# A change to a kernel

A Trainium2 kernel in raw Bass. Each change is traced through the code before it is run; then its result is given, and at the end why.

## The inputs

The reference program's inputs, by name, type and shape:

~~~text
x: float32 [2, 512, 1024]
ctx_4096: float32 [2, 1024, 1024]
L0_xattn_x1_scale: float32 [1]
L0_xattn_x1_zp: float32 [1]
L0_xattn_x2_scale: float32 [1]
L0_xattn_x2_zp: float32 [1]
L0_ffn_w1: int32 [22016, 64]
L0_ffn_s1: float32 [44032]
L0_ffn_w2: int32 [22016, 64]
L0_ffn_s2: float32 [44032]
L0_ffn_w3: int32 [22016, 64]
L0_ffn_s3: float32 [44032]
~~~

## The kernel

This version passes the check below. Parts that the changes do not touch are left out, as marked.

~~~python
from contextlib import ExitStack
import concourse.bass as bass
from concourse import mybir
P = 128
Q = 32
NQ = P // Q
D = 1024
ROWS = 1024
NB = 2
TT = ROWS // P
TPB = TT // NB
HALF = 512
GROUP = 64
HID = 2752
NG = HID // GROUP
SLOTS = 11
PER_Q = 10
PAIRS = 5
KC = D // P
HB = HID // Q
UB = (D // 2) // Q
EPS = 1e-5
CENTER = 128.0
ROUND = float(2 ** 23)
X_SCALE = float(2 ** 10)
W_SCALE = float(2 ** 10)
H_SHIFT = 13
# ... lines 28 to 32 left out
I32 = mybir.dt.int32
AX = mybir.AxisListType
RABS = bass.bass_isa.ReduceOp.absmax
def build(nc, x, ctx_in, s_x1, z_x1, s_x2, z_x2, w1, s1, w2, s2, w3, s3, out):
# ... lines 37 to 39 left out
    w13_rows = [w.rearrange("(h j) c -> h (j c)", j=8) for w in (w1, w3)]
# ... lines 41 to 43 left out
    with ExitStack() as es:
        def sb(name, shape, dt):
            return es.enter_context(nc.sbuf_tensor(name, shape, dt))
        def sem(name):
            return es.enter_context(nc.semaphore(name))
        x2 = sb("x2", [P, TT, D], F32)
        xT = sb("xT", [P, 2, KC, ROWS], F16)
        w13T = sb("w13T", [P, 2, 2, 2, KC, 256], F16)
        w2T = sb("w2T", [P, 2, 2, 2, 2, HALF], F16)
        ctxq = w2T[:, :, :, :, :, :].rearrange("p a b c d n -> p (a b c d n)").bitcast(BF16) \
            .rearrange("p (k n) -> p k n", k=KC)
        hT = sb("hT", [P, 2, 2, 2, ROWS], F16)
        raw13 = sb("raw13", [P, 2, 2, NQ, 2, GROUP], I32)
        land = sb("land", [P, 4, D], F32)
        raw2 = land[:, 0:3, :].bitcast(I32)
        raw2e = raw2[:, 0, :].rearrange("p (b c) -> p b c", c=GROUP)
        raw2o = raw2[:, 1:3, :].rearrange("p t n -> p (t n)").rearrange("p (b i c) -> p b i c", i=2, c=GROUP)
        w4 = sb("w4", [P, 2, D], I32)
        wt = sb("wt", [P, 2, D], F32)
        hbuf = sb("hbuf", [P, 2, HALF], F32)
        vbuf = sb("vbuf", [P, 2, D], F32)
        aq = sb("aq", [P, 2, D], BF16)
        aT = sb("aT", [P, KC, HALF], BF16)
        ccol = sb("ccol", [P, 2, HALF], F32)
        s13n = hT[:, 0, 0, :, :].rearrange("p e n -> p (e n)").bitcast(F32)[:, 0:2 * HB * 4] \
            .rearrange("p (m b g) -> p m b g", m=2, g=4)
        s13 = sb("s13", [P, 2, SLOTS, 2, NQ, 4], F32)
        s2t = sb("s2t", [P, UB, 53], F32)
        s2l = sb("s2l", [P, UB, 44], F32)
        ident = sb("ident", [P, P], F32)
        identb = sb("identb", [P, P], BF16)
        ones = sb("ones", [P, P], BF16)
        cst = sb("cst", [P, 16], F32)
# ... lines 77 to 79 left out
        lnA = sb("lnA", [P, NB, TPB], F32)
        lnB = sb("lnB", [P, NB, TPB], F32)
        ln2A = sb("ln2A", [P, NB, TPB], F32)
        rsum = sb("rsum", [P, NB, TPB], F32)
        rterm = sb("rterm", [P, NB, TPB], F32)
        smax = sb("smax", [P, 4], F32)
        gmax = sb("gmax", [P, 4], F32)
        sinv = sb("sinv", [P, 4], F32)
        sc = sb("sc", [P, 8], F32)
        ps = es.enter_context(nc.psum_tensor("ps", [P, 8, HALF], F32))
        S1, Z1, S2, Z2, R1, R2, D1, D2, S12, CS, CB, RS, TMP = range(13)
        def c(i):
            return cst[:, i:i + 1]
        CW1, CW3, CW2, SA, SH, SO = range(6)
        def k(i):
            return sc[:, i:i + 1]
        cst_in = sem("cst_in")
# ... lines 97 to 99 left out
        s2_in = sem("s2_in")
        raw13_in = [sem("raw1_in"), sem("raw3_in")]
        raw2_in = sem("raw2_in")
        zeroed = sem("zeroed")
        consts = sem("consts")
        s13_sorted = sem("s13_sorted")
        vchain = sem("vchain")
        cst_ok = sem("cst_ok")
# ... lines 108 to 123 stand in the diff
        s1_done = sem("s1_done")
        ccol_ok = sem("ccol_ok")
        s1_read = sem("s1_read")
        x2_ok = sem("x2_ok")
# ... lines 128 to 130 left out
        xT_lo = sem("xT_lo")
        unpacked = sem("unpacked")
        weighed = sem("weighed")
# ... lines 134 to 139 stand in the diff
        h_hi = sem("h_hi")
        h_lo = sem("h_lo")
        f2_done = sem("f2_done")
# ... lines 143 to 146 left out
            return 4 + 12 * v
        def piece_down(v):
            return 8 + 12 * v
# ... lines 150 to 170 stand in the diff
                    p0 = Q * a
                    even = bass.AP(w2.tensor, (5 * a + v) * GROUP, [[NG * GROUP, Q], [Q * NG * GROUP, UB], [1, GROUP]])
                    odd = bass.AP(w2.tensor, (5 * a + 21 + v) * GROUP,
                                  [[NG * GROUP, Q], [Q * NG * GROUP, UB], [1, 2 * GROUP]])
                    sp.dma_start(raw2e[p0:p0 + Q], even).then_inc(raw2_in, 16)
                    sp.dma_start(raw2o[p0:p0 + Q].rearrange("p b i c -> p b (i c)"), odd).then_inc(raw2_in, 16)
            def load_ctx(n):
                if n >= 4:
                    sp.wait_ge(ctx_rounded, n - 3)
# ... lines 180 to 204 stand in the diff
            with sp.Fori(1, PAIRS) as v:
                for m in range(2):
                    sp.wait_ge(unpacked, 12 * v - 8 + 2 * m + 2)
                    load_up(m, (2 * v * GROUP, PER_Q * GROUP, NQ))
                sp.wait_ge(unpacked, 12 * v)
                load_down(v)
                for m in range(2):
                    sp.wait_ge(unpacked, 12 * v + 2 * m + 2)
                    load_up(m, ((2 * v + 1) * GROUP, PER_Q * GROUP, NQ))
            for m in range(2):
                sp.wait_ge(unpacked, piece_up_odd(PAIRS - 1) + 2 * m + 2)
                load_up(m, (PAIRS * 2 * NQ * GROUP, GROUP, 3))
            sp.wait_ge(unpacked, piece_down(PAIRS - 1) + 4)
            for a in range(3):
                p0 = Q * a
                for row, dst in (((40 + a) // 2, raw2e[p0:p0 + Q]), ((40 + a + NG) // 2, raw2o[p0:p0 + Q, :, 0, :])):
                    sp.dma_start(dst, w2_pairs[:, :, row, :]).then_inc(raw2_in, 16)
            for t in range(TT):
                sp.wait_ge(f2_added, 16 * PAIRS + 2 * t + 2)
                sp.dma_start(out_rows[:, t, :], x2[:, t, :]).then_inc(out_done, 16)
            sp.wait_ge(out_done, 16 * TT)
        @block.gpsimd
        def _(pool):
            nc.gpsimd.memset(ident[:, :], 0.0).then_inc(zeroed, 1)
            nc.gpsimd.memset(identb[:, :], 0.0).then_inc(zeroed, 1)
            nc.gpsimd.memset(s13[:, :, SLOTS - 1, :, :, :], 0.0).then_inc(zeroed, 1)
            nc.gpsimd.memset(ones[:, :], 1.0).then_inc(consts, 1)
            pool.wait_ge(zeroed, 3)
# ... lines 233 to 255 stand in the diff
                act.wait_ge(var_ok, n + 1)
                nc.scalar.activation(rst[:, :], mv[:, :, 1], ACT.Sqrt).then_inc(std_ok, 1)
            def scale_x(b):
                act.wait_ge(ln1_ok, b + 1)
                for i in range(TPB):
# ... lines 261 to 292 stand in the diff
                    n = 2 * TPB * b + j
                    tt, cc = TPB * b + j // 2, 4 * (j % 2)
                    act.wait_ge(xT_psum, n + 1)
                    nc.scalar.copy(xT[:, 0, cc:cc + 4, P * tt:P * tt + P],
                                   ps[:, 6 + j % 2, :].rearrange("p (k t) -> p k t", k=4)).then_inc(xT_hi, 1)
# ... lines 298 to 311 stand in the diff
                act.wait_ge(h_ok, pos + 1)
                nc.scalar.copy(hT[:, 0, sp_, e, HALF * th:HALF * th + HALF], hbuf[:, e, :]).then_inc(h_hi, 1)
            act.wait_ge(cst_ok, 1)
            std(0)
# ... lines 316 to 346 stand in the diff
            down_hi(10, 1, P)
            silu(5, 1, 0, 1)
            act.wait_ge(f1_done, 6)
            up_hi(12, 0, 0)
            silu(6, 0, 1, 1)
            up_hi(14, 0, 1)
# ... lines 353 to 376 left out
        def _(dve):
            links = [0]
            def link(ins):
                links[0] += 1
                ins.then_inc(vchain, 1)
                dve.wait_ge(vchain, links[0])
            def mean_var(b, again):
                for i in range(TPB):
                    t = TPB * b + i
                    if again:
                        dve.wait_ge(x2_ok, 8 * b + 4 + i + 1)
                    else:
                        dve.wait_ge(x_in[t], 16)
                    for h in range(2):
                        ins = nc.vector.bn_stats(stats[:, i, h, :], x2[:, t, HALF * h:HALF * h + HALF])
                    link(ins)
                    ins = nc.vector.bn_aggr(mv[:, i, :], stats[:, i, :, :].rearrange("p h s -> p (h s)"))
                link(ins)
                nc.vector.tensor_scalar_add(mv[:, :, 1], mv[:, :, 1], EPS).then_inc(var_ok, 1)
            def norm_for_quant(b):
                dve.wait_ge(std_ok, 2 * b + 1)
                link(nc.vector.reciprocal(rst[:, :], rst[:, :]))
                link(nc.vector.tensor_scalar(lnA[:, b, :], rst[:, :], c(R1), None, ALU.mult))
                link(nc.vector.tensor_tensor(lnB[:, b, :], mv[:, :, 0], lnA[:, b, :], ALU.mult))
                nc.vector.tensor_scalar(lnB[:, b, :], lnB[:, b, :], -1.0, c(Z1), ALU.mult, ALU.add).then_inc(ln1_ok, 1)
# ... lines 402 to 437 stand in the diff
                link(nc.vector.tensor_scalar(ln2A[:, b, :], rst[:, :], X_SCALE, None, ALU.mult))
                for i in range(TPB + 1):
                    n = TPB * b + i
                    if i < TPB:
                        if i >= 2:
                            dve.wait_ge(xT_psum, 2 * (n - 1))
                        nc.vector.tensor_scalar(vbuf[:, n % 2, :].rearrange("p (f a r) -> p a f r", f=8, a=NQ),
                                                x2[:, n, :].rearrange("p (a f r) -> p a f r", a=NQ, f=8), mv[:, i, 0:1],
                                                ln2A[:, b, i:i + 1], ALU.subtract, ALU.mult).then_inc(xn_ok, 1)
                    if i:
                        for j in range(2):
                            tt, cc = n - 1, 4 * j
                            dve.wait_ge(xT_hi, 2 * tt + j + 1)
                            nc.vector.tensor_tensor(xT[:, 1, cc:cc + 4, P * tt:P * tt + P],
                                                    ps[:, 6 + j, :].rearrange("p (k t) -> p k t", k=4),
                                                    xT[:, 0, cc:cc + 4, P * tt:P * tt + P],
                                                    ALU.subtract).then_inc(xT_lo, 1)
            def unpack(dst, src, nib, piece=None):
                if nib == 0:
                    ins = nc.vector.tensor_scalar(dst, src, 4, None, ALU.arith_shift_right)
# ... lines 458 to 464 stand in the diff
                           nib).then_inc(unpacked, 1)
                for nib in range(2):
                    dve.wait_ge(unpacked, first + nib + 1)
                    v4 = w4[:, nib, :].rearrange("p (g c) -> p g c", c=GROUP)
                    sv = s13[:, m, bass.ds(s, 1), :, :, :].rearrange("p s e a (j n) -> p (s e a j) n", n=2)[:, :, nib:nib + 1]
                    nc.vector.tensor_tensor(v4.bitcast(F32), v4, sv.to_broadcast([P, 16, GROUP]),
# ... lines 471 to 485 stand in the diff
                    v4 = w4[0:np_, par, :].rearrange("p (b c) -> p b c", c=GROUP)
                    nc.vector.tensor_tensor(v4.bitcast(F32), v4, scale_of(par).to_broadcast([np_, UB, GROUP]),
                                            ALU.mult).then_inc(weighed, 1)
                for par in range(2):
                    dve.wait_ge(weighed, first + par + 1)
                    src = w4[0:np_, par, :].bitcast(F32).rearrange("p (b e r) -> p e b r", b=UB, e=2)
                    nc.vector.transpose(wt[0:np_, par, :].rearrange("p (e b r) -> p e b r", e=2, b=UB),
# ... lines 493 to 501 stand in the diff
                    src = ((raw2e[:, :, :], 0), (raw2o[:, :, 0, :], 1))
                else:
                    src = ((raw2e[:, :, :], 1), (raw2o[:, :, 1, :], 0))
                for par, (packed, nib) in enumerate(src):
                    unpack(w4[:, par, :].rearrange("p (b c) -> p b c", c=GROUP), packed, nib).then_inc(unpacked, 1)
                down_rest(first, sp_, P, lambda par: s2t[:, :, bass.ds(2 * v + (NG * par + sp_), 1)])
            def hidden(pos, e, sp_, th):
                dve.wait_ge(silu_ok, pos + 1)
                nc.vector.scalar_tensor_tensor(hbuf[:, e, :], ps[:, 2 * e + 1, :], k(SH), hbuf[:, e, :],
                                               ALU.mult, ALU.mult).then_inc(h_ok, 1)
                dve.wait_ge(h_hi, pos + 1)
                cols = slice(HALF * th, HALF * th + HALF)
                nc.vector.tensor_tensor(hT[:, 1, sp_, e, cols], hbuf[:, e, :], hT[:, 0, sp_, e, cols],
                                        ALU.subtract).then_inc(h_lo, 1)
            def add_down(base):
                for j in range(16):
                    dve.wait_ge(f2_done, base + j + 1)
                    dst = x2[:, j // 2, j % 2:D:2]
                    nc.vector.scalar_tensor_tensor(dst, ps[:, 4 + j % 4, :], k(SO), dst,
                                                   ALU.mult, ALU.add).then_inc(f2_added, 1)
            dve.wait_ge(cst_in, 64)
            link(nc.vector.reciprocal(c(R1), c(S1)))
            link(nc.vector.reciprocal(c(R2), c(S2)))
            link(nc.vector.tensor_scalar(c(D1), c(Z1), -1.0, CENTER, ALU.mult, ALU.add))
            link(nc.vector.tensor_scalar(c(D2), c(Z2), -1.0, CENTER, ALU.mult, ALU.add))
            link(nc.vector.tensor_tensor(c(S12), c(S1), c(S2), ALU.mult))
# ... lines 528 to 588 stand in the diff
            hidden(5, 1, 0, 1)
            up_weights(12, 2, 0, 0, 384)
            hidden(6, 0, 1, 1)
            up_weights(14, 2, 0, 1, 384)
            hidden(7, 1, 1, 1)
# ... lines 594 to 611 left out
            for par, src in enumerate((raw2e, raw2o[:, :, 0, :])):
                for a in range(3):
                    nib = (40 + a + NG * par) % 2
                    p0 = Q * a
                    ins = unpack(w4[p0:p0 + Q, par, :].rearrange("p (b c) -> p b c", c=GROUP), src[p0:p0 + Q], nib)
                ins.then_inc(unpacked, 1)
# ... lines 618 to 622 left out
        def _(pe):
            def turn_a(b):
                for i in range(TPB):
                    n = TPB * b + i
                    pe.wait_ge(x_rounded, n + 1)
                    if i >= 2:
                        pe.wait_ge(aT_ok, n - 1)
                    elif b:
                        pe.wait_ge(xT_lo, 2 * TPB * b)
                    bank = ps[:, 6 + n % 2, :].bitcast(BF16)
                    for kk in range(KC):
# ... lines 634 to 651 stand in the diff
                    if o == 1:
                        pe.wait_ge(ccol_ok, 2 * b + 1)
# ... lines 654 to 660 stand in the diff
                    n = TPB * b + i
                    pe.wait_ge(xn_ok, n + 1)
                    for j in range(2):
# ... lines 664 to 666 left out
                        else:
                            pe.wait_ge(xT_lo, m - 1)
                        for f in range(4):
                            at = P * (4 * (f // 2) + 2 * j + f % 2)
                            ins = nc.tensor.transpose(ps[:, 6 + j, P * f:P * f + P], vbuf[:, n % 2, at:at + P],
                                                      ident[:, :])
                        ins.then_inc(xT_psum, 1)
            def up(e, sp_, th):
                for m in range(2):
                    for kk in range(KC):
                        for wp, xp in ((0, 0), (0, 1), (1, 0)):
                            ins = nc.tensor.matmul(ps[:, 2 * e + m, :], w13T[:, sp_, m, wp, kk, P * e:P * e + P],
                                                   xT[:, xp, kk, HALF * th:HALF * th + HALF],
                                                   start=(kk == 0 and wp == 0 and xp == 0), stop=(kk == KC - 1 and wp == 1))
                ins.then_inc(f1_done, 1)
            def down_part(j, sp_, first, last):
                t, par = j // 2, j % 2
                for e in range(2):
                    for hp, wp in ((0, 0), (0, 1), (1, 0)):
                        ins = nc.tensor.matmul(ps[:, 4 + j % 4, :], hT[:, hp, sp_, e, P * t:P * t + P],
                                               w2T[:, sp_, wp, e, par, :],
                                               start=(first and e == 0 and hp == 0 and wp == 0),
# ... lines 689 to 695 stand in the diff
                pe.wait_ge(h_lo, f1_base)
                for j in range(4):
                    down_part(j, 1, False, True).then_inc(f2_done, 1)
                for j in range(4, 16):
                    pe.wait_ge(f2_added, base + j - 3)
                    down_part(j, 0, True, False)
                    down_part(j, 1, False, True).then_inc(f2_done, 1)
            pe.wait_ge(consts, 3)
# ... lines 704 to 742 stand in the diff
                    pe.wait_ge(h_lo, 8 * PAIRS + 2 + j // 4)
                down_part(j, 0, True, True).then_inc(f2_done, 1)
# ... lines 745 to 760 left out
~~~

## The check

Each version is built for the chip and then run in the instruction-level simulator with its race detector on. The run must end, and the outputs must be finite and agree with the reference within bounds. A version can fail by a data race, a semaphore race, a deadlock, NaN or inf, wrong values, a read of memory that it has not written, or a refusal by the build. The simulator fills memory that was never written with NaN and refuses most reads of bytes that still belong to an earlier tile. The race detector takes semaphore waits and drains, with what follows from them, as order. Queue order serves between TensorE's matmuls and transposes, except in the row-tile case below; on another engine it does not order a compute instruction's write after an earlier compute instruction's read, whatever the distance. It also counts as data races, when nothing orders them, two engines on one PSUM bank and 32-partition quadrant, reads included; two matmuls from different row tiles of one tiling mode into one bank and quadrant; and two Pool instructions in which different Q7 cores both read or both write the same 16 partitions, the cores being counted from each operand's start partition. A wait on an engine's compute instruction covers its earlier compute instructions. Most reads of SBUF or PSUM bytes last written under another tensor's name are refused, padding included.

## Change 1, to the kernel above

~~~diff
--- before.py
+++ after.py
@@ -108,16 +108,16 @@
         smax_ok = sem("smax_ok")
         gmax_ok = sem("gmax_ok")
         sc_ok = sem("sc_ok")
+        s2_scaled = sem("s2_scaled")
         var_ok = sem("var_ok")
         std_ok = sem("std_ok")
         ln1_ok = sem("ln1_ok")
         x_scaled = sem("x_scaled")
-        x_clamped = sem("x_clamped")
         x_rounded = sem("x_rounded")
-        rsum_ok = sem("rsum_ok")
         rterm_ok = sem("rterm_ok")
         ctx_scaled = sem("ctx_scaled")
-        ctx_clamped = sem("ctx_clamped")
+        ctx_whole = sem("ctx_whole")
+        x_whole = sem("x_whole")
         ctx_rounded = sem("ctx_rounded")
         aT_psum = sem("aT_psum")
         aT_ok = sem("aT_ok")
@@ -134,6 +134,7 @@
         turned = sem("turned")
         w_hi = sem("w_hi")
         w_lo = sem("w_lo")
+        w_lo_pool = sem("w_lo_pool")
         f1_done = sem("f1_done")
         silu_ok = sem("silu_ok")
         h_ok = sem("h_ok")
@@ -150,21 +151,19 @@
         def piece_up_even(v):
             return 12 + 12 * v
         LAST_DOWN = 4 + 12 * PAIRS
-        def s1_bank(h, o):
-            return (5 * h + o) % 6
+        def s1_bank(b, h, o):
+            return (5 * h + o + 2 * b) % 6
         @block.sync
         def _(sp):
-            for i, a in enumerate((s_x1, z_x1, s_x2, z_x2)):
-                sp.dma_start(cst[:, i:i + 1], a.partition_broadcast(P)).then_inc(cst_in, 16)
             def load_x(t):
                 sp.dma_start(x2[:, t, :], x_rows[:, t, :]).then_inc(x_in[t], 16)
             def load_up(m, first):
-                for aq_ in range(NQ):
+                for quad in range(NQ):
+                    row, step, n = first
                     for e in range(2):
-                        lo, step, n = first
-                        src = bass.AP(w13_rows[m].tensor, (lo + Q * e) * 512 + 128 * aq_,
+                        src = bass.AP(w13_rows[m].tensor, (row + Q * e) * 512 + 128 * quad,
                                       [[512, Q], [step * 512, n], [1, 128]])
-                        sp.dma_start(raw13[Q * aq_:Q * aq_ + Q, m, e, 0:n, :, :].rearrange("p a j c -> p a (j c)"),
+                        sp.dma_start(raw13[Q * quad:Q * quad + Q, m, e, 0:n, :, :].rearrange("p a j c -> p a (j c)"),
                                      src).then_inc(raw13_in[m], 16)
             def load_down(v):
                 for a in range(NQ):
@@ -180,25 +179,31 @@
                 sp.dma_start(land[:, n % 4, :], ctx_rows[:, n, :]).then_inc(ctx_in_s[n % 4], 16)
             for t in range(TPB):
                 load_x(t)
+            for i, a in enumerate((s_x1, z_x1, s_x2, z_x2)):
+                sp.dma_start(cst[:, i:i + 1], a.partition_broadcast(P)).then_inc(cst_in, 16)
             for n in range(4):
                 load_ctx(n)
-            load_up(0, (0, PER_Q * GROUP, NQ))
-            load_up(1, (0, PER_Q * GROUP, NQ))
             for m in range(2):
                 for a in range(NQ):
                     sp.dma_start(s13n[Q * a:Q * a + Q, m, :, :], s13_rows[m][:, :, 4 * a:4 * a + 4]).then_inc(s13_in, 16)
+            load_ctx(4)
+            load_up(0, (0, PER_Q * GROUP, NQ))
+            load_ctx(5)
+            load_up(1, (0, PER_Q * GROUP, NQ))
+            load_ctx(6)
+            load_ctx(7)
             for a in range(NQ):
                 sp.dma_start(s2t[Q * a:Q * a + Q, :, :], s2_pairs[:, :, PER_Q * a:PER_Q * a + 53]).then_inc(s2_in, 16)
             for a in range(3):
                 sp.dma_start(s2l[Q * a:Q * a + Q, :, :], s2_pairs[:, :, 40 + a:84 + a]).then_inc(s2_in, 16)
-            for n in range(4, KC):
-                load_ctx(n)
             for t in range(TPB, TT):
                 load_x(t)
+            for n in range(KC, KC + 4):
+                load_ctx(n)
             for m in range(2):
                 sp.wait_ge(unpacked, 2 * m + 2)
                 load_up(m, (GROUP, PER_Q * GROUP, NQ))
-            for n in range(KC, 2 * KC):
+            for n in range(KC + 4, 2 * KC):
                 load_ctx(n)
             sp.wait_ge(ctx_rounded, 2 * KC)
             load_down(0)
@@ -233,23 +238,15 @@
             for t in (ident, identb):
                 nc.gpsimd.affine_select(out=t[:, :], in_=t[:, :], compare_op=ALU.not_equal, fill=1.0, base=0,
                                         pattern=[[-1, P]], channel_multiplier=1).then_inc(consts, 1)
-            def clamp_x(b):
-                for i in range(TPB):
-                    n = TPB * b + i
-                    pool.wait_ge(x_scaled, n + 1)
-                    nc.gpsimd.tensor_scalar(vbuf[:, n % 2, :], vbuf[:, n % 2, :], 255.0, 0.0,
-                                            ALU.min, ALU.max).then_inc(x_clamped, 1)
-            def clamp_ctx(b):
-                for n in range(KC * b, KC * b + KC):
-                    pool.wait_ge(ctx_scaled, n + 1)
-                    nc.gpsimd.tensor_scalar(land[:, n % 4, :], land[:, n % 4, :], 255.0, 0.0,
-                                            ALU.min, ALU.max).then_inc(ctx_clamped, 1)
-            clamp_x(0)
-            clamp_ctx(0)
-            pool.wait_ge(smax_ok, 1)
-            nc.gpsimd.partition_all_reduce(gmax[:, :], smax[:, :], P, RABS).then_inc(gmax_ok, 1)
-            clamp_x(1)
-            clamp_ctx(1)
+            pool.wait_ge(smax_ok, 2)
+            nc.gpsimd.partition_all_reduce(gmax[:, 0:2], smax[:, 0:2], P, RABS).then_inc(gmax_ok, 1)
+            pool.wait_ge(smax_ok, 3)
+            nc.gpsimd.partition_all_reduce(gmax[:, 2:3], smax[:, 2:3], P, RABS).then_inc(gmax_ok, 1)
+            for q in range(8):
+                sp_, m, nib = q // 4, (q // 2) % 2, q % 2
+                part = w13T[:, sp_, m, :, 4 * nib:4 * nib + 4, :].rearrange("p h k n -> p h (k n)")
+                pool.wait_ge(w_hi, q + 1)
+                nc.gpsimd.tensor_tensor(part[:, 1, :], wt[:, nib, :], part[:, 0, :], ALU.subtract).then_inc(w_lo_pool, 1)
         @block.scalar
         def _(act):
             def std(n):
@@ -261,32 +258,23 @@
                     n = TPB * b + i
                     if n >= 2:
                         act.wait_ge(x_rounded, n - 1)
-                    nc.scalar.activation(vbuf[:, n % 2, :], x2[:, n, :], ACT.Identity, scale=lnA[:, b, i:i + 1],
+                    nc.scalar.activation(vbuf[:, n % 2, :], x2[:, n, :], ACT.Relu, scale=lnA[:, b, i:i + 1],
                                          bias=lnB[:, b, i:i + 1]).then_inc(x_scaled, 1)
             def scale_ctx(b):
                 for n in range(KC * b, KC * b + KC):
                     act.wait_ge(ctx_in_s[n % 4], 16 * (n // 4 + 1))
-                    nc.scalar.activation(land[:, n % 4, :], land[:, n % 4, :], ACT.Identity, scale=c(R2),
+                    nc.scalar.activation(land[:, n % 4, :], land[:, n % 4, :], ACT.Relu, scale=c(R2),
                                          bias=c(Z2)).then_inc(ctx_scaled, 1)
             def copy_aT(b, i):
                 n = TPB * b + i
                 act.wait_ge(aT_psum, n + 1)
                 nc.scalar.copy(aT[:, :, P * i:P * i + P],
                                ps[:, 6 + n % 2, :].bitcast(BF16).rearrange("p (k t) -> p k t", k=KC)).then_inc(aT_ok, 1)
-            def row_sum(b, i):
-                n = TPB * b + i
-                act.wait_ge(x_rounded, n + 1)
-                if n:
-                    act.wait_ge(rsum_ok, n)
-                nc.scalar.activation(junk(b), aq[:, n % 2, :], ACT.Identity,
-                                     accum_out=rsum[:, b, i:i + 1]).then_inc(rsum_ok, 1)
-            def junk(b):
-                return hT[:, 1, 1, 1, :]
             def col_sum(b, h):
                 act.wait_ge(s1_done, 10 * b + 5 * h + 1)
                 if b:
                     act.wait_ge(x2_ok, 4 * (2 * b + h - 1))
-                nc.scalar.activation(ccol[:, h, :], ps[:, s1_bank(h, 0), :], ACT.Identity, scale=c(CS),
+                nc.scalar.activation(ccol[:, h, :], ps[:, s1_bank(b, h, 0), :], ACT.Identity, scale=c(CS),
                                      bias=c(CB)).then_inc(ccol_ok, 1)
             def turn_x_hi(b):
                 for j in range(2 * TPB):
@@ -298,14 +286,13 @@
             def up_hi(first, sp_, m):
                 for nib in range(2):
                     act.wait_ge(turned, first + nib + 1)
-                    nc.scalar.activation(w13T[:, sp_, m, 0, 4 * nib:4 * nib + 4, :].rearrange("p k n -> p (k n)"),
-                                         wt[:, nib, :], ACT.Identity, scale=k(CW1 + m)).then_inc(w_hi, 1)
+                    nc.scalar.copy(w13T[:, sp_, m, 0, 4 * nib:4 * nib + 4, :].rearrange("p k n -> p (k n)"),
+                                   wt[:, nib, :]).then_inc(w_hi, 1)
             def down_hi(first, sp_, np_):
                 for par in range(2):
                     act.wait_ge(turned, first + par + 1)
-                    nc.scalar.activation(w2T[0:np_, sp_, 0, :, par, :],
-                                         wt[0:np_, par, :].rearrange("p (e n) -> p e n", e=2), ACT.Identity,
-                                         scale=sc[0:np_, CW2:CW2 + 1]).then_inc(w_hi, 1)
+                    nc.scalar.copy(w2T[0:np_, sp_, 0, :, par, :],
+                                   wt[0:np_, par, :].rearrange("p (e n) -> p e n", e=2)).then_inc(w_hi, 1)
             def silu(pos, e, sp_, th):
                 act.wait_ge(f1_done, pos + 1)
                 nc.scalar.activation(hbuf[:, e, :], ps[:, 2 * e, :], ACT.Silu, scale=k(SA)).then_inc(silu_ok, 1)
@@ -316,31 +303,30 @@
             scale_x(0)
             for i in range(TPB):
                 copy_aT(0, i)
-                row_sum(0, i)
             scale_ctx(0)
-            act.wait_ge(sc_ok, 1)
+            col_sum(0, 0)
             up_hi(0, 0, 0)
+            col_sum(0, 1)
             up_hi(2, 0, 1)
-            for h in range(2):
-                col_sum(0, h)
             std(1)
             turn_x_hi(0)
-            up_hi(4, 1, 0)
-            silu(0, 0, 0, 0)
-            up_hi(6, 1, 1)
-            silu(1, 1, 0, 0)
             std(2)
             scale_x(1)
-            for i in range(TPB):
+            copy_aT(1, 0)
+            act.wait_ge(sc_ok, 1)
+            silu(0, 0, 0, 0)
+            for i in range(1, TPB):
                 copy_aT(1, i)
-                row_sum(1, i)
             scale_ctx(1)
+            silu(1, 1, 0, 0)
+            col_sum(1, 0)
+            up_hi(4, 1, 0)
+            col_sum(1, 1)
+            up_hi(6, 1, 1)
+            std(3)
+            turn_x_hi(1)
             silu(2, 0, 1, 0)
             silu(3, 1, 1, 0)
-            for h in range(2):
-                col_sum(1, h)
-            std(3)
-            turn_x_hi(1)
             act.wait_ge(s1_done, 20)
             down_hi(8, 0, P)
             silu(4, 0, 0, 1)
@@ -402,36 +388,41 @@
             def round_x(b):
                 for i in range(TPB):
                     n = TPB * b + i
-                    dve.wait_ge(x_clamped, n + 1)
+                    dve.wait_ge(x_scaled, n + 1)
+                    nc.vector.tensor_scalar(vbuf[:, n % 2, :], vbuf[:, n % 2, :], 255.0, ROUND,
+                                            ALU.min, ALU.add).then_inc(x_whole, 1)
                     if n >= 2:
                         dve.wait_ge(aT_psum, n - 1)
-                        dve.wait_ge(rsum_ok, n - 1)
-                    nc.vector.tensor_scalar(aq[:, n % 2, :], vbuf[:, n % 2, :], ROUND, ROUND + CENTER,
-                                            ALU.add, ALU.subtract).then_inc(x_rounded, 1)
+                    dve.wait_ge(x_whole, n + 1)
+                    nc.vector.tensor_scalar(aq[:, n % 2, :], vbuf[:, n % 2, :], ROUND + CENTER, None,
+                                            ALU.subtract, ALU.add,
+                                            accum_out=rsum[:, b, i:i + 1]).then_inc(x_rounded, 1)
             def round_ctx(b):
                 if b:
                     dve.wait_ge(s1_done, 10)
                 for n in range(KC * b, KC * b + KC):
-                    dve.wait_ge(ctx_clamped, n + 1)
-                    nc.vector.tensor_scalar(ctxq[:, n % KC, :], land[:, n % 4, :], ROUND, ROUND + CENTER,
-                                            ALU.add, ALU.subtract).then_inc(ctx_rounded, 1)
+                    dve.wait_ge(ctx_scaled, n + 1)
+                    nc.vector.tensor_scalar(land[:, n % 4, :], land[:, n % 4, :], 255.0, ROUND,
+                                            ALU.min, ALU.add).then_inc(ctx_whole, 1)
+                    dve.wait_ge(ctx_whole, n + 1)
+                    nc.vector.tensor_scalar(ctxq[:, n % KC, :], land[:, n % 4, :], ROUND + CENTER, None,
+                                            ALU.subtract).then_inc(ctx_rounded, 1)
             def row_terms(b):
-                dve.wait_ge(rsum_ok, TPB * (b + 1))
+                dve.wait_ge(x_rounded, TPB * (b + 1))
                 nc.vector.tensor_scalar(rterm[:, b, :], rsum[:, b, :], c(RS), None, ALU.mult).then_inc(rterm_ok, 1)
-            def residual(b):
-                for h in range(2):
-                    dve.wait_ge(ccol_ok, 2 * b + h + 1)
-                    for i in range(TPB):
-                        t = TPB * b + i
-                        n = 8 * b + 4 * h + i
-                        dve.wait_ge(s1_done, 10 * b + 5 * h + i + 2)
-                        cols = x2[:, t, HALF * h:HALF * h + HALF]
-                        nc.vector.scalar_tensor_tensor(cols, ps[:, s1_bank(h, i + 1), :], c(S12), cols,
-                                                       ALU.mult, ALU.add).then_inc(s1_read, 1)
-                        dve.wait_ge(s1_read, n + 1)
-                        dve.wait_ge(rterm_ok, b + 1)
-                        nc.vector.scalar_tensor_tensor(cols, cols, rterm[:, b, i:i + 1], ccol[:, h, :],
-                                                       ALU.add, ALU.add).then_inc(x2_ok, 1)
+            def residual_half(b, h):
+                for i in range(TPB):
+                    dve.wait_ge(s1_done, 10 * b + 5 * h + i + 2)
+                    cols = x2[:, TPB * b + i, HALF * h:HALF * h + HALF]
+                    nc.vector.scalar_tensor_tensor(cols, ps[:, s1_bank(b, h, i + 1), :], c(S12), cols,
+                                                   ALU.mult, ALU.add).then_inc(s1_read, 1)
+                dve.wait_ge(ccol_ok, 2 * b + h + 1)
+                dve.wait_ge(rterm_ok, b + 1)
+                for i in range(TPB):
+                    dve.wait_ge(s1_read, 8 * b + 4 * h + i + 1)
+                    cols = x2[:, TPB * b + i, HALF * h:HALF * h + HALF]
+                    nc.vector.scalar_tensor_tensor(cols, cols, rterm[:, b, i:i + 1], ccol[:, h, :],
+                                                   ALU.add, ALU.add).then_inc(x2_ok, 1)
             def norm_and_turn(b):
                 dve.wait_ge(std_ok, 2 * b + 2)
                 link(nc.vector.reciprocal(rst[:, :], rst[:, :]))
@@ -458,7 +449,7 @@
                 else:
                     ins = nc.vector.tensor_scalar(dst, src, 28, 28, ALU.logical_shift_left, ALU.arith_shift_right)
                 return ins
-            def up_weights(first, s, sp_, m, loads):
+            def up_weights(first, s, sp_, m, loads, own_low=True):
                 dve.wait_ge(raw13_in[m], loads)
                 for nib in range(2):
                     unpack(w4[:, nib, :], raw13[:, m, :, :, :, :].rearrange("p e a j c -> p (e a j c)"),
@@ -471,15 +462,18 @@
                                             ALU.mult).then_inc(weighed, 1)
                 for nib in range(2):
                     dve.wait_ge(weighed, first + nib + 1)
+                    if not own_low and first:
+                        dve.wait_ge(w_lo_pool, first + nib - 1)
                     src = w4[:, nib, :].bitcast(F32).rearrange("p (b f r) -> p f b r", b=8, f=4)
                     nc.vector.transpose(wt[:, nib, :].rearrange("p (f b r) -> p f b r", f=4, b=8),
                                         src).then_inc(turned, 1)
-                for nib in range(2):
-                    dve.wait_ge(w_hi, first + nib + 1)
-                    nc.vector.scalar_tensor_tensor(
-                        w13T[:, sp_, m, 1, 4 * nib:4 * nib + 4, :].rearrange("p k n -> p (k n)"), wt[:, nib, :],
-                        k(CW1 + m), w13T[:, sp_, m, 0, 4 * nib:4 * nib + 4, :].rearrange("p k n -> p (k n)"),
-                        ALU.mult, ALU.subtract).then_inc(w_lo, 1)
+                if own_low:
+                    for nib in range(2):
+                        dve.wait_ge(w_hi, first + nib + 1)
+                        nc.vector.tensor_tensor(
+                            w13T[:, sp_, m, 1, 4 * nib:4 * nib + 4, :].rearrange("p k n -> p (k n)"), wt[:, nib, :],
+                            w13T[:, sp_, m, 0, 4 * nib:4 * nib + 4, :].rearrange("p k n -> p (k n)"),
+                            ALU.subtract).then_inc(w_lo, 1)
             def down_rest(first, sp_, np_, scale_of):
                 for par in range(2):
                     dve.wait_ge(unpacked, first + par + 1)
@@ -493,9 +487,9 @@
                                         src).then_inc(turned, 1)
                 for par in range(2):
                     dve.wait_ge(w_hi, first + par + 1)
-                    nc.vector.scalar_tensor_tensor(
+                    nc.vector.tensor_tensor(
                         w2T[0:np_, sp_, 1, :, par, :], wt[0:np_, par, :].rearrange("p (e n) -> p e n", e=2),
-                        sc[0:np_, CW2:CW2 + 1], w2T[0:np_, sp_, 0, :, par, :], ALU.mult, ALU.subtract).then_inc(w_lo, 1)
+                        w2T[0:np_, sp_, 0, :, par, :], ALU.subtract).then_inc(w_lo, 1)
             def down_weights(first, v, sp_):
                 dve.wait_ge(raw2_in, 128 * v + 128)
                 if sp_ == 0:
@@ -528,61 +522,77 @@
             link(nc.vector.tensor_tensor(c(CS), c(S12), c(D1), ALU.mult))
             link(nc.vector.tensor_tensor(c(RS), c(S12), c(D2), ALU.mult))
             nc.vector.tensor_scalar(c(CB), c(RS), c(D1), float(D), ALU.mult, ALU.mult).then_inc(cst_ok, 1)
+            def powers(lo, hi):
+                g, r = gmax[:, lo:hi], sinv[:, lo:hi]
+                link(nc.vector.tensor_scalar(g, g, float(2.0 ** -40), None, ALU.max))
+                link(nc.vector.tensor_scalar(g.bitcast(I32), g.bitcast(I32), 0x7F800000, None, ALU.bitwise_and))
+                link(nc.vector.reciprocal(r, g))
+                link(nc.vector.tensor_scalar(sc[:, CW1 + lo:CW1 + hi], r, W_SCALE, None, ALU.mult))
+            def down_scales():
+                dve.wait_ge(s2_in, 112)
+                link(nc.vector.memset(smax[:, 3:4], 0.0))
+                nc.vector.tensor_reduce(smax[:, 2:3], s2t[:, :, :].rearrange("p b g -> p (b g)"), AX.X,
+                                        ALU.max, apply_absolute_value=True)
+                link(nc.vector.tensor_reduce(smax[0:3 * Q, 3:4], s2l[0:3 * Q, :, :].rearrange("p b g -> p (b g)"),
+                                             AX.X, ALU.max, apply_absolute_value=True))
+                nc.vector.tensor_tensor(smax[:, 2:3], smax[:, 2:3], smax[:, 3:4], ALU.max).then_inc(smax_ok, 1)
+                dve.wait_ge(gmax_ok, 2)
+                powers(2, 3)
+                nc.vector.tensor_scalar(s2t[:, :, :], s2t[:, :, :], k(CW2), None, ALU.mult)
+                nc.vector.tensor_scalar(s2l[0:3 * Q, :, :], s2l[0:3 * Q, :, :], sc[0:3 * Q, CW2:CW2 + 1], None,
+                                        ALU.mult).then_inc(s2_scaled, 1)
+                link(nc.vector.tensor_scalar(k(SA), gmax[:, 0:1], 1.0 / (X_SCALE * W_SCALE), None, ALU.mult))
+                link(nc.vector.tensor_scalar(k(SH), sinv[:, 0:1], 1.0 / (X_SCALE * W_SCALE * 2 ** H_SHIFT), None,
+                                             ALU.mult))
+                link(nc.vector.tensor_tensor(k(SO), gmax[:, 0:1], gmax[:, 1:2], ALU.mult))
+                nc.vector.tensor_scalar(k(SO), k(SO), gmax[:, 2:3], float(2 ** H_SHIFT) / W_SCALE,
+                                        ALU.mult, ALU.mult).then_inc(sc_ok, 1)
             mean_var(0, False)
             norm_for_quant(0)
             round_x(0)
             row_terms(0)
             dve.wait_ge(s13_in, 128)
-            dve.wait_ge(zeroed, 3)
             for m in range(2):
-                nc.vector.tensor_copy(
+                nc.vector.tensor_reduce(smax[:, m:m + 1], s13n[:, m, :, :].rearrange("p b g -> p (b g)"), AX.X,
+                                        ALU.max, apply_absolute_value=True).then_inc(smax_ok, 1)
+            dve.wait_ge(gmax_ok, 1)
+            powers(0, 2)
+            for m in range(2):
+                nc.vector.tensor_scalar(
                     s13[:, m, 0:2 * PAIRS, :, :, :].rearrange("p s e a g -> p a (s e) g"),
-                    s13n[:, m, 0:80, :].rearrange("p (a s) g -> p a s g", a=NQ)).then_inc(s13_sorted, 1)
-                nc.vector.tensor_copy(
+                    s13n[:, m, 0:80, :].rearrange("p (a s) g -> p a s g", a=NQ), k(CW1 + m), None,
+                    ALU.mult).then_inc(s13_sorted, 1)
+                dve.wait_ge(zeroed, 3)
+                nc.vector.tensor_scalar(
                     s13[:, m, 2 * PAIRS, :, 0:3, :].rearrange("p e a g -> p a e g"),
-                    s13n[:, m, 80:86, :].rearrange("p (a e) g -> p a e g", a=3)).then_inc(s13_sorted, 1)
-                nc.vector.tensor_reduce(smax[:, m:m + 1], s13n[:, m, :, :].rearrange("p b g -> p (b g)"), AX.X,
-                                        ALU.max, apply_absolute_value=True)
-            dve.wait_ge(s2_in, 112)
-            link(nc.vector.memset(smax[:, 3:4], 0.0))
-            nc.vector.tensor_reduce(smax[:, 2:3], s2t[:, :, :].rearrange("p b g -> p (b g)"), AX.X,
-                                    ALU.max, apply_absolute_value=True)
-            link(nc.vector.tensor_reduce(smax[0:3 * Q, 3:4], s2l[0:3 * Q, :, :].rearrange("p b g -> p (b g)"), AX.X,
-                                         ALU.max, apply_absolute_value=True))
-            nc.vector.tensor_tensor(smax[:, 2:3], smax[:, 2:3], smax[:, 3:4], ALU.max).then_inc(smax_ok, 1)
+                    s13n[:, m, 80:86, :].rearrange("p (a e) g -> p a e g", a=3), k(CW1 + m), None,
+                    ALU.mult).then_inc(s13_sorted, 1)
             round_ctx(0)
-            dve.wait_ge(gmax_ok, 1)
-            link(nc.vector.tensor_scalar(gmax[:, :], gmax[:, :], float(2.0 ** -40), None, ALU.max))
-            link(nc.vector.tensor_scalar(gmax[:, :].bitcast(I32), gmax[:, :].bitcast(I32), 0x7F800000, None,
-                                         ALU.bitwise_and))
-            link(nc.vector.reciprocal(sinv[:, :], gmax[:, :]))
-            link(nc.vector.tensor_scalar(sc[:, CW1:CW2 + 1], sinv[:, 0:3], W_SCALE, None, ALU.mult))
-            link(nc.vector.tensor_scalar(k(SA), gmax[:, 0:1], 1.0 / (X_SCALE * W_SCALE), None, ALU.mult))
-            link(nc.vector.tensor_scalar(k(SH), sinv[:, 0:1], 1.0 / (X_SCALE * W_SCALE * 2 ** H_SHIFT), None, ALU.mult))
-            link(nc.vector.tensor_tensor(k(SO), gmax[:, 0:1], gmax[:, 1:2], ALU.mult))
-            nc.vector.tensor_scalar(k(SO), k(SO), gmax[:, 2:3], float(2 ** H_SHIFT) / W_SCALE,
-                                    ALU.mult, ALU.mult).then_inc(sc_ok, 1)
             dve.wait_ge(s13_sorted, 4)
-            dve.wait_ge(sc_ok, 1)
-            up_weights(0, 0, 0, 0, 128)
-            up_weights(2, 0, 0, 1, 128)
-            residual(0)
+            residual_half(0, 0)
+            up_weights(0, 0, 0, 0, 128, False)
+            residual_half(0, 1)
+            up_weights(2, 0, 0, 1, 128, False)
             mean_var(0, True)
             norm_and_turn(0)
-            up_weights(4, 1, 1, 0, 256)
-            hidden(0, 0, 0, 0)
-            up_weights(6, 1, 1, 1, 256)
-            hidden(1, 1, 0, 0)
+            down_scales()
             mean_var(1, False)
             norm_for_quant(1)
             round_x(1)
             row_terms(1)
+            hidden(0, 0, 0, 0)
             round_ctx(1)
+            hidden(1, 1, 0, 0)
+            up_weights(4, 1, 1, 0, 256, False)
+            residual_half(1, 0)
+            up_weights(6, 1, 1, 1, 256, False)
+            residual_half(1, 1)
+            mean_var(1, True)
+            norm_and_turn(1)
             hidden(2, 0, 1, 0)
             hidden(3, 1, 1, 0)
-            residual(1)
-            mean_var(1, True)
-            norm_and_turn(1)
+            dve.wait_ge(s2_scaled, 1)
+            dve.wait_ge(w_lo_pool, 8)
             down_weights(8, 0, 0)
             hidden(4, 0, 0, 1)
             down_weights(10, 0, 1)
@@ -634,18 +644,18 @@
                         ins = nc.tensor.transpose(bank[:, P * kk:P * kk + P], aq[:, n % 2, P * kk:P * kk + P],
                                                   identb[:, :])
                     ins.then_inc(aT_psum, 1)
-            def product_tile(h, o, kk):
+            def product_tile(b, h, o, kk):
                 w = ones[:, :] if o == 0 else aT[:, kk, P * (o - 1):P * o]
-                return nc.tensor.matmul(ps[:, s1_bank(h, o), :], w, ctxq[:, kk, HALF * h:HALF * h + HALF],
+                return nc.tensor.matmul(ps[:, s1_bank(b, h, o), :], w, ctxq[:, kk, HALF * h:HALF * h + HALF],
                                         start=(kk == 0), stop=(kk == KC - 1))
             def product(b):
                 pe.wait_ge(aT_ok, TPB * (b + 1))
                 if b:
-                    pe.wait_ge(h_ok, 4)
+                    pe.wait_ge(h_ok, 2)
                 for kk in range(KC):
                     pe.wait_ge(ctx_rounded, KC * b + kk + 1)
                     for o in range(5):
-                        ins = product_tile(0, o, kk)
+                        ins = product_tile(b, 0, o, kk)
                         if kk == KC - 1:
                             ins.then_inc(s1_done, 1)
                 for o in range(5):
@@ -654,7 +664,7 @@
                     if o >= 2:
                         pe.wait_ge(s1_read, 8 * b + o - 1)
                     for kk in range(KC):
-                        ins = product_tile(1, o, kk)
+                        ins = product_tile(b, 1, o, kk)
                     ins.then_inc(s1_done, 1)
             def turn_x(b):
                 for i in range(TPB):
@@ -689,7 +699,7 @@
                                                stop=(last and e == 1 and hp == 1))
                 return ins
             def down(base, f1_base, w_ready):
-                pe.wait_ge(w_lo, w_ready)
+                pe.wait_ge(w_lo, w_ready - 8)
                 pe.wait_ge(h_lo, f1_base - 1)
                 for j in range(4):
                     down_part(j, 0, True, False)
@@ -704,39 +714,39 @@
             turn_a(0)
             product(0)
             turn_x(0)
+            pe.wait_ge(xT_lo, 2 * TPB)
             pe.wait_ge(s1_read, 8)
-            pe.wait_ge(xT_lo, 2 * TPB)
-            pe.wait_ge(w_lo, 4)
+            pe.wait_ge(w_lo_pool, 4)
             up(0, 0, 0)
             up(1, 0, 0)
-            pe.wait_ge(w_lo, 8)
-            for e in range(2):
-                pe.wait_ge(h_ok, e + 1)
-                up(e, 1, 0)
             turn_a(1)
             product(1)
+            pe.wait_ge(s1_read, 12)
+            pe.wait_ge(ccol_ok, 4)
+            pe.wait_ge(w_lo_pool, 8)
+            up(0, 1, 0)
+            pe.wait_ge(s1_read, 16)
+            up(1, 1, 0)
             turn_x(1)
-            pe.wait_ge(s1_read, 16)
             pe.wait_ge(xT_lo, 4 * TPB)
             for g in range(4):
-                if g >= 2:
-                    pe.wait_ge(h_ok, 4 + g - 1)
+                pe.wait_ge(h_ok, 4 + g - 1)
                 up(g % 2, g // 2, 1)
             down(0, 8, piece_down(0) + 4)
             with pe.Fori(1, PAIRS) as v:
-                pe.wait_ge(w_lo, 12 * v + 4)
+                pe.wait_ge(w_lo, 12 * v - 4)
                 for g in range(8):
                     if g == 4:
-                        pe.wait_ge(w_lo, 12 * v + 8)
+                        pe.wait_ge(w_lo, 12 * v)
                     pe.wait_ge(h_ok, 8 * v + g - 1)
                     up(g % 2, g // 4, (g // 2) % 2)
                 pe.wait_ge(f2_added, 16 * v)
                 down(16 * v, 8 * v + 8, 12 * v + 12)
-            pe.wait_ge(w_lo, LAST_DOWN)
+            pe.wait_ge(w_lo, LAST_DOWN - 8)
             for g in range(4):
                 pe.wait_ge(h_ok, 8 * PAIRS + g - 1)
                 up(g % 2, 0, g // 2)
-            pe.wait_ge(w_lo, LAST_DOWN + 2)
+            pe.wait_ge(w_lo, LAST_DOWN - 6)
             for j in range(16):
                 pe.wait_ge(f2_added, 16 * PAIRS + j - 3)
                 if j % 8 == 0:
~~~

### Trace

1. The hunks, in order.
 - Semaphores: `s2_scaled`, `ctx_whole`, `x_whole`, `w_lo_pool` are added; `x_clamped`, `rsum_ok`, `ctx_clamped` are dropped.
 - `s1_bank` gains `b` (PSUM banks 0 to 5).
 - SP: `cst`, `land`, `raw13`, `s13n`, `s2t`, `s2l`, `x2` loads are reordered.
 - Pool: the clamps leave. Two reductions (`gmax[:, 0:2]`, `gmax[:, 2:3]`) and eight subtractions into the low half of `w13T` arrive.
 - ACT: Identity becomes Relu, `row_sum` leaves, `up_hi`/`down_hi` become plain copies, and the order changes.
 - DVE: rounding takes two steps, `rsum` comes from `accum_out`, `residual` is split, `up_weights` gains `own_low`, scales are folded into `s13`, `s2t`, `s2l`, and the order changes.
 - PE: banks take `b`, `w_lo` waits drop by 8, `w_lo_pool` waits are added, and the order changes.

2. SP loads. `load_ctx(4)` waits `ctx_rounded` 1, ahead of the `raw13` loads. Does rounding ctx 0 need `raw13`? `round_ctx(0)` stands after `s13_in` 128 and `gmax_ok` 1, and both come from loads issued before `load_ctx(4)`. `raw13` is first needed in `up_weights(0)`, after `round_ctx(0)`. The `s13_in` total is 2*4*16 = 128. `load_ctx(8)` to `load_ctx(11)` wait 5 to 8, all inside `round_ctx(0)`. `load_ctx(12)` waits 9, which `round_ctx(1)` gives from slots already loaded. No cycle here.

3. Rounding values. Relu gives the lower clamp, and `min 255, add 2^23` stores a whole number in fp32. Subtracting 8388736 gives -128 to 127, exact in BF16. `x_whole` and `ctx_whole` order each read after the in-place write. `aq` is rewritten after `aT_psum` n-1, its only remaining reader. `row_terms` waits `x_rounded` 4(b+1), which follows the `rsum` writes. The form with `None` for the second scalar and `ALU.add` beside `accum_out` is one on which the Trainium skill does not say how the builder reads it; the natural reading is a sum, with an fp32 destination.

4. `vbuf` between users. `scale_x(1)` writes slots 0 and 1 after ACT's `turn_x_hi(0)`, whose last wait is `xT_psum` 8, so all transposes of batch 0 have read. `norm_and_turn` follows `row_terms`' wait on `x_rounded`. Both are ordered.

5. PSUM banks. For b=0, h0 takes 0,1,2,3,4 and h1 takes 5,0,1,2,3. For b=1, h0 takes 2,3,4,5,0 and h1 takes 1,2,3,4,5. `product(1)` writes bank 5, last read by `col_sum(0, 1)`. `s1_read` 8 alone would not cover that read, since the first loop of `residual_half` does not wait on `ccol_ok`. PE has however waited `xT_lo` 8, which comes after `norm_and_turn(0)` and so after `ccol_ok` 2. Banks 0 to 3 from the first `up` calls are released by `h_ok` 2. `up(0, 1, 0)` takes bank 0 (b=1, h0, o=4: `s1_read` 12) and bank 1 (ones: `ccol_ok` 4). `up(1, 1, 0)` takes 2 and 3 after `s1_read` 16. These hold.

6. `w4` with `own_low=False`. The removed `w_hi` waits used to stand between the transpose's read of `w4` and the next unpack's write. Is that write still ordered? Between `up_weights(0)` and `up_weights(2)` stands `residual_half(0, 1)`, which waits `s1_read` 5 to 8 on DVE's own later instructions. A wait on them covers the earlier transposes. Before `up_weights(6)`, `residual_half(1, 0)` does the same.

7. `wt` and the new Pool reader. DVE transposes into `wt[:, nib, :]`, ACT copies it, and Pool reads it and then increments `w_lo_pool`. The guard is `if not own_low and first: dve.wait_ge(w_lo_pool, first + nib - 1)`.
 - first=0: no wait.
 - first=2: waits 1 and 2.
 - first=4: waits 3 and 4.
 - first=6: waits 5 and 6.
 The counts name the right instructions for memory order. Pool's q-th subtraction waits `w_hi` q+1, so ACT's read is covered too.

8. Can Pool deliver `w_lo_pool` 1 when DVE asks for it? Pool's program after the constants is:
 - `pool.wait_ge(smax_ok, 2)`, reduction, `gmax_ok` 1;
 - `pool.wait_ge(smax_ok, 3)`, reduction, `gmax_ok` 2;
 - then `for q in range(8)`, with q=0 waiting `w_hi` 1 and incrementing `w_lo_pool` to 1.
 So `w_lo_pool` leaves 0 only after `smax_ok` reaches 3.

9. Who raises `smax_ok`? The two `tensor_reduce(smax[:, m:m + 1], ...)` in the main DVE sequence give 1 and 2. The third is the `tensor_tensor(smax[:, 2:3], ...)` inside `down_scales()`. No other printed line increments it.

10. Where is `down_scales()` called? The DVE order is: two reduces, `powers(0, 2)`, sort, `round_ctx(0)`, `residual_half(0, 0)`, `up_weights(0, 0, 0, 0, 128, False)`, `residual_half(0, 1)`, `up_weights(2, 0, 0, 1, 128, False)`, `mean_var(0, True)`, `norm_and_turn(0)`, `down_scales()`. In `up_weights(2, ...)`, nib=0 meets `dve.wait_ge(w_lo_pool, 1)` with `smax_ok` at 2. DVE is one in-order queue, so `down_scales()` cannot be reached. Pool stands at `smax_ok >= 3` with value 2. DVE stands at `w_lo_pool >= 1` with value 0. Each waits for the other on every schedule.

11. Is that point reached? `up_weights(0)` needs `raw13_in` 128, eight loads of 16. ACT: `col_sum(0, 0)` waits `s1_done` 1, then `up_hi(0, 0, 0)` uses `turned` 1 and 2 and raises `w_hi` to 2, then `col_sum(0, 1)` waits `s1_done` 6. PE gives that after the h0 pass, and its o=1 wait is `ccol_ok` 1. All are met. ACT then blocks in `up_hi(2, 0, 1)` on `turned` 3, and PE in `turn_x(0)` on `xn_ok` 1. SP passes `unpacked` 4 and stops at `load_ctx(12)` on `ctx_rounded` 9. Nothing outside the pair can release it.

12. Remaining places. `powers(0, 2)` writes `sc` columns 0 and 1 and `powers(2, 3)` writes column 2, matching `k(CW1 + m)` and `k(CW2)`. The `w_lo` waits drop by 8, matching the eight increments moved to Pool: 12v+4 to 12v-4, and `LAST_DOWN + 2` to `LAST_DOWN - 6`. `s13` slot 10 is written after `zeroed` 3. DVE waits `w_lo_pool` 8 before `down_weights(8, ...)` reuses `wt`. The Pool subtraction has only SBUF operands, legal for that engine.

13. Weighing. The `accum_out` form is a small risk of a build refusal, and no unordered access was found before the stall. The cycle between DVE's `w_lo_pool` 1 and Pool's `smax_ok` 3 is certain on every schedule. The forecast is that the run stops in a deadlock during the second `up_weights` call.

Verdict before the run: it deadlocks (chance of passing: 2 in 100).

### Result

The version deadlocked.

~~~text
DeadlockException: Deadlock detected!
simulate(): machine quiescent with 29 timeline(s) still parked — deadlock:
  core 0 I-134: parked on SemWait { wait: SyncWait { sync_type: semaphore, id: 136, ant_name: Some("ctx_rounded"), wait_mode: sem_ge_imm, wait_value: Some(9), wait_reg: None }, receive_overhead_ns: 0 }
  core 0 I-1826: parked on SemWait { wait: SyncWait { sync_type: semaphore, id: 143, ant_name: Some("xn_ok"), wait_mode: sem_ge_imm, wait_value: Some(1), wait_reg: None }, receive_overhead_ns: 12 }
  core 0 I-392: parked on SemWait { wait: SyncWait { sync_type: semaphore, id: 123, ant_name: Some("smax_ok"), wait_mode: sem_ge_imm, wait_value: Some(3), wait_reg: None }, receive_overhead_ns: 35 }
  core 0 I-454: parked on SemWait { wait: SyncWait { sync_type: semaphore, id: 149, ant_name: Some("turned"), wait_mode: sem_ge_imm, wait_value: Some(3), wait_reg: None }, receive_overhead_ns: 8 }
[cut]
~~~

## Trying a fix

Step 10 found this fault: I-392 is Pool's `pool.wait_ge(smax_ok, 3)`. As step 11 lists, `turned` 3 (I-454), `xn_ok` 1 (I-1826) and `ctx_rounded` 9 (I-134) follow from it. DVE's `w_lo_pool` line is likely in the cut part. Pool must subtract before that wait.

~~~diff
--- before.py
+++ after.py
@@ -241,7 +241,8 @@
             pool.wait_ge(smax_ok, 2)
             nc.gpsimd.partition_all_reduce(gmax[:, 0:2], smax[:, 0:2], P, RABS).then_inc(gmax_ok, 1)
-            pool.wait_ge(smax_ok, 3)
-            nc.gpsimd.partition_all_reduce(gmax[:, 2:3], smax[:, 2:3], P, RABS).then_inc(gmax_ok, 1)
             for q in range(8):
+                if q == 4:
+                    pool.wait_ge(smax_ok, 3)
+                    nc.gpsimd.partition_all_reduce(gmax[:, 2:3], smax[:, 2:3], P, RABS).then_inc(gmax_ok, 1)
                 sp_, m, nib = q // 4, (q // 2) % 2, q % 2
                 part = w13T[:, sp_, m, :, 4 * nib:4 * nib + 4, :].rearrange("p h k n -> p h (k n)")
~~~

Pool's first four subtractions now need only `w_hi` 1 to 4, which `up_hi(0, 0, 0)` and `up_hi(2, 0, 1)` give before `down_scales()`. The reduction then gives `gmax_ok` 2 before q=4 needs `w_hi` 5, so neither side waits on the other. The later waits of ACT, PE and SP trace through to the end. What remains is a fault that the stall hid, such as the `accum_out` sum or a race in the batch 1 order. Chance of passing: 85 in 100.

The patched version passed the check.

The run confirms that the cycle is gone and nothing it hid fails the check; it was not run on a chip. The patch cures the fault; the second reduction now stands behind four subtractions in Pool's queue. "Pool must subtract before that wait" is too strong: by the code, `down_scales()` right after `round_ctx(0)` would also break the cycle, untested. "neither side waits on the other" is also too strong: DVE still waits for `gmax_ok` 2 and Pool for `smax_ok` 3, but these waits no longer close a cycle.

## Why change 1 failed

The deciding rule comes from the code: two in-order instruction streams each wait for an increment that lies behind the other's wait. Before the change DVE formed the low halves itself, and `smax_ok` was raised once, before any `up_weights`. A chip would hang too; the Trainium skill's "Debugging Trainium Hangs" names unsatisfiable semaphore waits as a usual cause. Not run on a chip.

The trace in hindsight. The forecast was right, and deciding steps 8 to 10 hold. Recounted: `raw13_in` needs 4 * 2 * 16 = 128, and the `s1_bank` values of step 5 agree. Step 11's predicted resting places for ACT, PE and SP are the ones printed. The failing run also settles that the build accepted the `accum_out` form doubted in steps 3 and 13. That run stopped early; the patched version, which keeps the form, ran to the end with outputs within bounds.

To carry over. When work moves to another in-order engine and a buffer-release wait goes with it, list every wait ahead of the first release increment on that engine, and check that its source does not lie, directly or through another engine's wait, behind the new wait in the waiting engine's queue.
